# A change to a kernel

A Trainium2 kernel in raw Bass. Each change is traced through the code before it is run; then its result is given, and at the end why.

## The inputs

From the reference program:

~~~python
kernel_name = 'mk_adj_resnorm_d2_adj_r2_4db42d'
_drawn_inputs = setup_inputs
def setup_inputs(seed: int=0):
    np.random.seed(seed)
    _w = jnp.asarray
    def _rec_inputs():
        import jax
        import jax.numpy as jnp
        _gk = jax.random.key(seed)
        x = -0.0002928 + 1 * jax.random.normal(jax.random.fold_in(_gk, 1), (4096, 256), jnp.float32)
        _w = (1.0 + jnp.arange(4096, dtype=jnp.float32)) ** (-0.5)
        _w = _w / _w.mean()
        _pij = jnp.clip(0.00195312 * _w[:, None] * _w[None, :], 0.0, 1.0)
        _a = jax.random.uniform(jax.random.fold_in(_gk, 2), (4096, 4096)) < _pij
        adj = _a.astype(jnp.int32)
        return (x, adj)
    x, adj = _rec_inputs()
    def _L0_gnn_setup():
        import jax, jax.numpy as jnp
        import numpy as np
        EPS = 1e-08
        key = jax.random.key(seed)
        k1, k2, k3 = jax.random.split(key, 3)
        N, IN_DIM, OUT_DIM = (4096, 256, 256)
        h = jax.random.normal(k1, (N, IN_DIM), dtype=jnp.float32)
        adj = jax.random.randint(k2, (N, N), 0, 2, dtype=jnp.int32)
        W = jax.random.normal(k3, (OUT_DIM, IN_DIM), dtype=jnp.float32) * (1.0 / np.sqrt(IN_DIM))
        return {'h': h, 'adj': adj, 'W': W}
    _L0_gnn_all = _L0_gnn_setup()
    _L0_gnn_in = {k: v for k, v in _L0_gnn_all.items() if k in ('W',)}
    del _L0_gnn_all
    def _L1_gnn_setup():
        import jax, jax.numpy as jnp
        import numpy as np
        N, D_IN, D_OUT = (4096, 256, 256)
        key = jax.random.key(seed)
        ks = jax.random.split(key, 8)
        scale_in = 1.0 / np.sqrt(D_IN)
        scale_cat = 1.0 / np.sqrt(2 * D_OUT)
        return {'x': jax.random.normal(ks[0], (N, D_IN), dtype=jnp.float32), 'adj': jax.random.randint(ks[1], (N, N), 0, 2, dtype=jnp.int32), 'W_self': jax.random.uniform(ks[2], (D_IN, D_OUT), jnp.float32, -scale_in, scale_in), 'b_self': jax.random.uniform(ks[3], (D_OUT,), jnp.float32, -scale_in, scale_in), 'W_nb': jax.random.uniform(ks[4], (D_IN, D_OUT), jnp.float32, -scale_in, scale_in), 'b_nb': jax.random.uniform(ks[5], (D_OUT,), jnp.float32, -scale_in, scale_in), 'W_comb': jax.random.uniform(ks[6], (2 * D_OUT, D_OUT), jnp.float32, -scale_cat, scale_cat), 'b_comb': jax.random.uniform(ks[7], (D_OUT,), jnp.float32, -scale_cat, scale_cat)}
    _L1_gnn_all = _L1_gnn_setup()
    _L1_gnn_in = {k: v for k, v in _L1_gnn_all.items() if k in ('W_self', 'b_self', 'W_nb', 'b_nb', 'W_comb', 'b_comb')}
    del _L1_gnn_all
    return {'x': x, 'adj': adj, 'L0_gnn_W': _L0_gnn_in['W'], 'L1_gnn_W_self': _L1_gnn_in['W_self'], 'L1_gnn_b_self': _L1_gnn_in['b_self'], 'L1_gnn_W_nb': _L1_gnn_in['W_nb'], 'L1_gnn_b_nb': _L1_gnn_in['b_nb'], 'L1_gnn_W_comb': _L1_gnn_in['W_comb'], 'L1_gnn_b_comb': _L1_gnn_in['b_comb']}
def setup_inputs(seed=0):
    import zlib
    import numpy as np
    out = dict(_drawn_inputs(seed))
    spreads = {}
    factors = {'L1_gnn_b_self': 6.225, 'L1_gnn_b_nb': 5.271, 'L1_gnn_b_comb': 3.169}
    for name, (base, spread) in spreads.items():
        noise = np.random.default_rng([zlib.crc32(name.encode()), seed]).standard_normal(out[name].shape)
        drawn = base * np.exp(spread * noise) if base else spread * noise
        out[name] = jnp.asarray(drawn.astype(out[name].dtype))
    for name, factor in factors.items():
        out[name] = (out[name] * factor).astype(out[name].dtype)
    return out
~~~

## The kernel

This version passes the check below. Parts that the changes do not touch are left out, as marked.

~~~python
from contextlib import ExitStack
import concourse.bass as bass
from concourse import mybir
F32, F16, F8, I32, U8 = (mybir.dt.float32, mybir.dt.float16, mybir.dt.float8e4, mybir.dt.int32,
                          mybir.dt.uint8)
ALU = mybir.AluOpType
ACT = mybir.ActivationFunctionType
AX = mybir.AxisListType
P = 128
N, D = 4096, 256
KD = D // P
NB = N // P
GB = 4
G = NB // GB
GW = GB * P
NPAIR = G // 2
HW = GW // 2
STEP_TILES = 2 * GB
DIRECT = {0: 0, 1: 1, 4: 2, 5: 3}
TURNED = {2: (0, 0), 3: (0, 1), 6: (1, 0), 7: (1, 1)}
MGROUP0_STEP = 4
AHEAD = 3
AUG = D + 2
COS_EPS = 1e-8
LN_EPS = 1e-5
UNIT_SCALE = 4096.0
PROB_SCALE = 4096.0
FEAT_RANGE = 16384.0
NORM_SCALE = 2048.0
EPS_MATTERS_BELOW = 0.5
def wait(engine, semaphore, value):
    if not (isinstance(value, int) and value <= 0):
        engine.wait_ge(semaphore, value)
def wait_apart(engine, semaphore, value, passed):
    wait(engine, semaphore, value)
    if not isinstance(value, int):
        engine.sem_inc(passed, 1)
def tiles_before(a):
    pairs = sum(G - 1 - k for k in range(a))
    return GB * a + STEP_TILES * pairs, GB * (a + pairs), (GB * a + STEP_TILES * pairs) // 2
class Steps:
    def __init__(self, engine, semaphore, base):
        self.engine, self.semaphore, self.base, self.count = engine, semaphore, base, 0
    def step(self, instruction):
        instruction.then_inc(self.semaphore, 1)
        self.count += 1
        return self.base + self.count
    def join(self, value):
        self.engine.wait_ge(self.semaphore, value)
def gnn_program(nc, xT, x, adjT, w0T, w_selfT, b_self, w_nbT, b_nb, w_comb, b_comb, out):
    mask_spill = nc.dram_tensor("mask_spill", [G, P, NB, GW], U8, kind="Internal").ap()
    x1_spill = nc.dram_tensor("x1_spill", [G, P, GB, D], F32, kind="Internal").ap()
    mix_extremes_dram = nc.dram_tensor("mix_extremes_dram", [P, 2], F32, kind="Internal").ap()
    norm_row_dram = nc.dram_tensor("norm_row_dram", [NB, P], F32, kind="Internal").ap()
# ... lines 55 to 60 left out
    with ctx:
        def sb(name, shape, dt):
            return ctx.enter_context(nc.sbuf_tensor(name, shape, dt))
        def sem(name):
            return ctx.enter_context(nc.semaphore(name))
        big = sb("big", [P, G, GB * (AUG + D) // 2], F32)
        big16 = big[:, :, :].bitcast(F16)
        def wh_of(g):
            return big[:, g, 0:GB * D].rearrange("p (b d) -> p b d", d=D)
        def partial_of(g):
            return big[:, g, 0:GB * (D + 1)].rearrange("p (b d) -> p b d", d=D + 1)
        def x1_hi_of(g):
            return big16[:, g, 0:GB * AUG].rearrange("p (b d) -> p b d", d=AUG)
        def x1_lo_of(g):
            return big16[:, g, GB * AUG:GB * (AUG + D)].rearrange("p (b d) -> p b d", d=D)
        unitT_hi = sb("unitT_hi", [P, KD, N], F16)
        unitT_lo = sb("unitT_lo", [P, KD, N], F16)
# ... lines 78 to 82 left out
        expo = work[:, 0:4 * GW].rearrange("p (r i) -> p r i", r=GB)
        prob = work[:, 4 * GW:8 * GW].rearrange("p (r i) -> p r i", r=GB)
        prob_hi = sb("prob_hi", [P, GB, GW], F16)
        prob_lo = sb("prob_lo", [P, GB, GW], F16)
        adj_sb = sb("adj_sb", [P, 4, 2 * GW], I32)
# ... lines 88 to 93 left out
        norm_bc = mgroup[:, 1, :].bitcast(F32)
# ... lines 95 to 103 left out
        ident = sb("ident", [P, P], F32)
# ... lines 105 to 110 left out
        damp = sb("damp", [P, 2, GW], F32)
# ... lines 112 to 143 left out
        ps = ctx.enter_context(nc.psum_tensor("ps", [P, 8, GW], F32))
        def wh_ps(slot, b):
            return ps[:, 2 * slot + b // 2, (b % 2) * D:(b % 2 + 1) * D]
        def unitT_ps(slot, half):
            return ps[:, 4 + 2 * half + slot, :].bitcast(F16).rearrange("p (k i) -> p k i", k=KD)
        def score_ps(tile):
            return ps[:, tile % 2, :]
        def turned_ps(u, width):
            return ps[:, 2 + u, 0:width]
        def attn_ps(q, width):
            return ps[:, 4 + q, 0:width]
        def agg_ps(q, width):
            return ps[:, (2 + q) % 4, 0:width]
        def tr_ps(slot):
            return ps[:, 6 + slot, :]
        def dense_ps(slot):
            return ps[:, 4 + slot, 0:D]
# ... lines 161 to 194 left out
        flag_ready = sem("flag_ready")
        diag_arg_ready = sem("diag_arg_ready")
        diag_exp_ready = sem("diag_exp_ready")
        feat_ready = sem("feat_ready")
        adj_loaded = [sem(f"adj_loaded{i}") for i in range(4)]
        mask_ready = sem("mask_ready")
        mask_stored = [sem(f"mask_stored{i}") for i in range(4)]
        score_done = sem("score_done")
        score_damped = sem("score_damped")
        exp_ready = sem("exp_ready")
        prob_ready = sem("prob_ready")
        prob_hi_ready = sem("prob_hi_ready")
        prob_lo_ready = sem("prob_lo_ready")
        attn_done = sem("attn_done")
        turned_copied = sem("turned_copied")
        attn_copied = sem("attn_copied")
        xres_loaded = sem("xres_loaded")
        moments_ready = sem("moments_ready")
        rstd_ready = sem("rstd_ready")
# ... lines 214 to 221 left out
        damp_step = sem("damp_step")
# ... lines 223 to 237 left out
        def _(sync):
            def load_xT(g):
                sync.dma_start(xT_sb[:, g % 4], xT_v[:, :, g * GW:(g + 1) * GW]).then_inc(xT_loaded[g % 4], 16)
            sync.dma_start(w0T_sb[:, :, :], w0T.rearrange("(k p) n -> p k n", p=P)).then_inc(w0_loaded, 16)
            for g in range(4):
                load_xT(g)
            def load_direct(a, b, m, slot):
                sync.dma_start(adj_sb[:, slot, :].rearrange("p (s i) -> p s i", s=2),
                               adjT_v[b, :, 2 * m:2 * m + 2, a * GW:(a + 1) * GW]).then_inc(adj_loaded[slot], 16)
            def load_turned(a, b, h, slot):
                sync.dma_start(adj_sb[:, slot, :].rearrange("p (s i) -> p s i", s=GB),
                               adjT_v[a, :, :, bass.ds(b * GW + h * HW, HW)]).then_inc(adj_loaded[slot], 16)
            def load_unit(a, b, m, slot):
                if m % 2 == 0:
                    load_direct(a, b, m // 2, slot)
                else:
                    load_turned(a, b, m // 2, slot)
            def store_direct(a, b, m, slot):
                sync.dma_start(mask_spill[a, :, bass.ds(b * GB + 2 * m, 2), :],
                               mask[:, slot, :].bitcast(U8).rearrange("p (s i) -> p s i", s=2)).then_inc(mask_stored[slot], 16)
            def store_turned(a, b, h, slot):
                sync.dma_start(mask_spill[b, :, a * GB:(a + 1) * GB, h * HW:(h + 1) * HW],
                               mask[:, slot, :].bitcast(U8).rearrange("p (s i) -> p s i", s=GB)).then_inc(mask_stored[slot], 16)
# ... lines 261 to 279 left out
            def diagonal(a):
                t0, _, u0 = tiles_before(a)
                for m in range(2):
                    slot = (u0 + m) % 4
                    if a + 1 < G:
                        sync.wait_ge(prob_ready, t0 + 2 * m + 2)
                        load_unit(a, a + 1, m + 2, slot)
                    sync.wait_ge(mask_ready, u0 + m + 1)
                    store_direct(a, a, m, slot)
# ... lines 289 to 304 left out
            def load_mgroup(ig, slot):
                sync.dma_start(mgroup[:, slot, :].bitcast(U8), mask_spill[ig].rearrange("p b i -> p (b i)")).then_inc(mgroup_loaded[slot], 16)
# ... lines 307 to 330 left out
            def load_xb(ig, q):
                sync.dma_start(xres[:, q, :], x1_spill[ig, :, q, :]).then_inc(xb_loaded[q], 16)
            for q in range(GB):
                load_xb(0, q)
            def finish(ig, slot, last_pair):
                for q in range(GB):
                    wait_apart(sync, y_ready, ig * GB + q + 1, sync_passed)
                    sync.dma_start(out_v[ig * GB + q], rows[:, q, :]).then_inc(y_stored[q], 16)
                    if not (last_pair and slot == 1):
                        load_xb(ig + 1, q)
                if not last_pair:
                    load_mgroup(ig + 2, slot)
# ... lines 343 to 350 left out
        def _(pool):
# ... lines 352 to 363 left out
            def norms(g):
                cols = slice(g * GB, (g + 1) * GB)
                pool.wait_ge(nsq_ready, g + 1)
                pool.tensor_tensor(nsq_safe[:, cols], nsq[:, cols], tiny[:, :], ALU.add).then_inc(pool_step, 1)
                pool.wait_ge(pool_step, g * 3 + 1)
                pool.tensor_tensor(rnorm[:, cols], nsq_safe[:, cols], minus_half[:, :], ALU.pow).then_inc(pool_step, 1)
                pool.wait_ge(pool_step, g * 3 + 2)
                pool.tensor_tensor(norm[:, cols], nsq[:, cols], rnorm[:, cols], ALU.mult).then_inc(pool_step, 1)
                pool.wait_ge(pool_step, g * 3 + 3)
                pool.tensor_tensor(unit_mul[:, cols], rnorm[:, cols], unit_scale[:, :], ALU.mult).then_inc(norm_ready, 1)
# ... lines 374 to 379 left out
            def inv_std(b, q):
                pool.wait_ge(moments_ready, b + 1)
                pool.tensor_tensor(var_eps[:, q:q + 1], meanvar[:, q, 1:2], ln_eps[:, :], ALU.add).then_inc(pool_step, 1)
                pool.wait_ge(pool_step, PHASE0_POOL + 1 + b)
                pool.tensor_tensor(rstd[:, q:q + 1], var_eps[:, q:q + 1], minus_half[:, 0:1], ALU.pow).then_inc(rstd_ready, 1)
# ... lines 385 to 388 left out
        def _(act):
            def squares(g):
                act.wait_ge(wh_copied, g + 1)
                wait(act, nsq_ready, g)
                for b in range(GB):
                    ins = act.activation(rows[:, b, :], wh_of(g)[:, b, :], ACT.Square,
                                         accum_out=nsq[:, g * GB + b:g * GB + b + 1])
                ins.then_inc(nsq_ready, 1)
            def unitT_out(g):
                act.wait_ge(unitT_done, g + 1)
                act.activation(unitT_hi[:, :, g * GW:(g + 1) * GW], unitT_ps(g % 2, 0), ACT.Copy).then_inc(unitT_hi_ready, 1)
            def unit_heads(g):
                act.wait_ge(norm_ready, g + 1)
                wait(act, unitT_done, g - 1)
                for b in range(GB):
                    ins = act.activation(unit[:, g % 2, 0, b, :], wh_of(g)[:, b, :], ACT.Copy,
                                         scale=unit_mul[:, g * GB + b:g * GB + b + 1])
                ins.then_inc(unit_hi_ready, 1)
            squares(0)
            squares(1)
            unit_heads(0)
            def setup_out(n, to, bank, width):
                act.wait_ge(setup_done, n + 1)
                act.wait_ge(nsq_ready, G)
                act.activation(to, ps[:, bank, 0:width], ACT.Copy).then_inc(setup_copied, 1)
            for g in range(1, G):
                if g + 1 < G:
                    squares(g + 1)
                unit_heads(g)
                if g == G - 2:
                    setup_out(0, mixw[:, 0:KD, :].rearrange("p k n -> p (k n)"), 3, KD * D)
                if g == G - 1:
                    setup_out(1, mixw[:, KD:2 * KD, :].rearrange("p k n -> p (k n)"), 1, KD * D)
                unitT_out(g - 1)
            act.wait_ge(flag_ready, 1)
            eps_matters = act.value_load(eps_flag[0:1, 0:1], min_val=0, max_val=1)
            def exponentials(t, f, r, since):
                with act.If(eps_matters == 1):
                    wait_apart(act, score_damped, f + 1, act_passed)
                wait_apart(act, score_done, t + 1, act_passed)
                wait(act, prob_ready, t - since + 1)
                act.activation(expo[:, r, :], score_ps(r), ACT.Exp, scale=1.0 / (UNIT_SCALE * UNIT_SCALE)).then_inc(exp_ready, 1)
            def heads(t, s):
                act.wait_ge(prob_ready, t + 1)
                wait(act, attn_done, t - GB + 1)
                act.activation(prob_hi[:, s, :], prob[:, s, :], ACT.Copy, scale=PROB_SCALE).then_inc(prob_hi_ready, 1)
            def unit_mask(u_slot, s, stored):
                wait_apart(act, mask_stored[u_slot], stored, act_passed)
                act.activation(mask[:, u_slot, :], prob[:, s:s + 2, :].rearrange("p r i -> p (r i)"), ACT.Sign,
                               saturate=False).then_inc(mask_ready, 1)
            def diagonal(a):
                t0, f0, u0 = tiles_before(a)
                exponentials(t0, f0, 0, STEP_TILES)
                if a == 0:
                    unitT_out(G - 1)
                for j in range(GB):
                    if j + 1 < GB:
                        exponentials(t0 + j + 1, f0 + j + 1, j + 1, STEP_TILES if j == 0 else STEP_TILES - 2)
                    heads(t0 + j, j)
                    if j % 2:
                        u = u0 + j // 2
                        unit_mask(u % 4, j - 1, 16 * (u // 4))
            def pair(a, b):
                t0, f0, u0 = (first + more for first, more in zip(tiles_before(a), (GB, GB, 2)))
                n = b - a - 1
                tile = lambda j: n * STEP_TILES + (t0 + j)
                exponentials(tile(0), n * GB + f0, 0, GB)
                exponentials(tile(1), n * GB + (f0 + 1), 1, GB)
                for j in range(STEP_TILES):
                    if j == 2:
                        exponentials(tile(4), n * GB + (f0 + 2), 2, GB + 2)
                    heads(tile(j), j % GB)
                    if j == 3:
                        exponentials(tile(5), n * GB + (f0 + 3), 3, GB + 2)
                    if j % 2:
                        m = j // 2
                        unit_mask((u0 + m) % 4, (j - 1) % GB, n * 16 + 16 * ((u0 + m) // 4))
            for a in range(G):
                diagonal(a)
                if a == 0:
                    setup_out(2, bias_bc[:, :], 3, D)
                    act.wait_ge(diag_arg_ready, 1)
                    act.activation(diag_e[:, :], diag_a[:, :], ACT.Exp).then_inc(diag_exp_ready, 1)
                    pair(0, 1)
                if a < G - 2:
# ... lines 474 to 477 left out
            def mean_and_transposes(b, q):
                slot = q % 2
                act.wait_ge(agg_done, b + 1)
                act.wait_ge(rdeg_ready, b + 1)
                wait(act, tr_done, b - 1)
                act.activation(agg[:, slot, :], agg_ps(q, D), ACT.Copy, scale=rdeg[:, q:q + 1]).then_inc(agg_ready, 1)
                act.wait_ge(tr_done, b + 1)
                wait(act, dense_done, b - 1)
                act.activation(tr_split[:, slot, 0].rearrange("p k i -> p (k i)"), tr_ps(slot), ACT.Copy,
                               scale=NORM_SCALE).then_inc(tr_ready, 1)
            for q in range(GB):
                mean_and_transposes(q, q)
# ... lines 490 to 493 left out
        def _(dve):
            def widen_biases():
                dve.wait_ge(setup_loaded, 16 * 6)
                dve.wait_ge(ones_ready, 2)
                for k in range(2 * KD):
                    ins = dve.tensor_scalar(bias_wide[:, k, :], ones[:, :], bias_col[:, k:k + 1], None, ALU.mult)
                ins.then_inc(bias_wide_ready, 1)
            def copy_wh(g):
                dve.wait_ge(wh_done, g + 1)
                dve.tensor_copy(wh_of(g).rearrange("p (a b) d -> p a (b d)", a=2),
                                ps[:, 2 * (g % 2):2 * (g % 2) + 2, :]).then_inc(wh_copied, 1)
            def unit_tails(g):
                dve.wait_ge(unit_hi_ready, g + 1)
                dve.wait_ge(wh_copied, g + 1)
                for b in range(GB):
                    ins = dve.scalar_tensor_tensor(out=unit[:, g % 2, 1, b, :], in0=wh_of(g)[:, b, :],
                                                   scalar=unit_mul[:, g * GB + b:g * GB + b + 1],
                                                   in1=unit[:, g % 2, 0, b, :], op0=ALU.mult, op1=ALU.subtract)
                ins.then_inc(unit_ready, 1)
            def unitT_out(g):
                dve.wait_ge(unitT_done, g + 1)
                dve.tensor_copy(unitT_lo[:, :, g * GW:(g + 1) * GW], unitT_ps(g % 2, 1)).then_inc(unitT_lo_ready, 1)
# ... lines 516 to 533 left out
            chain.join(chain.step(dve.tensor_scalar(scale_row[0:1, 1:2], scale_row[0:1, 2:3], 1e-30, 1.0 / FEAT_RANGE, ALU.max, ALU.mult)))
            dve.reciprocal(scale_row[0:1, 0:1], scale_row[0:1, 1:2]).then_inc(scale_row_ready, 1)
            chain.join(chain.step(dve.tensor_reduce(scale_row[0:1, 3:4], ps[0:1, 2, P:2 * P], AX.X, ALU.min)))
            dve.tensor_scalar(eps_flag[0:1, :], scale_row[0:1, 3:4], EPS_MATTERS_BELOW, None, ALU.is_lt).then_inc(flag_ready, 1)
# ... lines 538 to 542 left out
            def split_features(g):
                grp = bass.ds(g * GB, GB)
                dve.tensor_scalar(feat_hi[:, grp, 0:D], wh_of(g), scales[:, 0:1], None, ALU.mult).then_inc(feat_hi_step, 1)
                dve.wait_ge(feat_hi_step, g + 1)
                dve.scalar_tensor_tensor(out=feat_lo[:, grp, :], in0=wh_of(g), scalar=scales[:, 0:1],
                                         in1=feat_hi[:, grp, 0:D], op0=ALU.mult, op1=ALU.subtract).then_inc(feat_ready, 1)
# ... lines 549 to 552 left out
            def diagonal_weights():
                chain.join(chain.step(dve.tensor_scalar(diag_b[:, :], nsq[:, :], COS_EPS, None, ALU.add)))
                chain.join(chain.step(dve.reciprocal(diag_w[:, :], diag_b[:, :])))
                dve.tensor_tensor(diag_a[:, :], nsq[:, :], diag_w[:, :], ALU.mult).then_inc(diag_arg_ready, 1)
                dve.wait_ge(diag_loaded, 16)
                chain.join(chain.step(dve.tensor_scalar(diag_b[:, :], adj_diag[:, :], 0.0, -PROB_SCALE, ALU.is_gt, ALU.mult)))
                dve.wait_ge(diag_exp_ready, 1)
                chain.join(chain.step(dve.scalar_tensor_tensor(out=diag_w[:, :], in0=diag_b[:, :], scalar=PROB_SCALE,
                                                               in1=diag_e[:, :], op0=ALU.add, op1=ALU.mult)))
            def weight_extreme(e, op):
                dve.wait_ge(setup_copied, 2)
                dve.tensor_reduce(mix_extremes[:, e:e + 1], mixw[:, :, :].rearrange("p k n -> p (k n)"), AX.X, op).then_inc(mix_extremes_ready, 1)
            def weight_scales():
                dve.wait_ge(mix_extremes_loaded, 16)
                dve.reduce_max(mix_max[:, 0:1], mix_extremes_bc, AX.X)
                chain.join(chain.step(dve.tensor_reduce(mix_max[:, 1:2], mix_extremes_bc, AX.X, ALU.min)))
                chain.join(chain.step(dve.scalar_tensor_tensor(out=mix_max[:, 2:3], in0=mix_max[:, 1:2], scalar=-1.0,
                                                               in1=mix_max[:, 0:1], op0=ALU.mult, op1=ALU.max)))
                chain.join(chain.step(dve.tensor_scalar(mix_scales[:, 1:2], mix_max[:, 2:3], 1e-30, 1.0 / FEAT_RANGE, ALU.max, ALU.mult)))
                dve.tensor_scalar(mix_scales[:, 2:3], mix_scales[:, 1:2], 1.0 / NORM_SCALE, None, ALU.mult)
                chain.join(chain.step(dve.reciprocal(mix_scales[:, 0:1], mix_scales[:, 1:2])))
            def split_weights(part):
                ks = slice(part * KD, (part + 1) * KD)
                chain.join(chain.step(dve.tensor_scalar(mixw_hi[:, ks, :], mixw[:, ks, :], mix_scales[:, 0:1], None, ALU.mult)))
                dve.scalar_tensor_tensor(out=mixw_lo[:, ks, :], in0=mixw[:, ks, :], scalar=mix_scales[:, 0:1],
                                         in1=mixw_hi[:, ks, :], op0=ALU.mult, op1=ALU.subtract).then_inc(mixw_ready, 1)
            def damping(a, jb, t, f, r):
                with dve.If(eps_matters == 1):
                    dve.wait_ge(norm_bc_loaded, 16)
                    dve.wait_ge(score_done, t + 1)
                    n_i = norm_bc[:, a * GW:(a + 1) * GW]
                    n_j = norm[:, bass.ds(jb, 1)]
                    dve.tensor_scalar(damp[:, 0, :], n_i, n_j, COS_EPS, ALU.mult, ALU.add).then_inc(damp_step, 1)
                    dve.wait_ge(damp_step, f * 3 + 1)
                    dve.reciprocal(damp[:, 1, :], damp[:, 0, :]).then_inc(damp_step, 1)
                    dve.wait_ge(damp_step, f * 3 + 2)
                    dve.scalar_tensor_tensor(out=damp[:, 0, :], in0=n_i, scalar=n_j, in1=damp[:, 1, :],
                                             op0=ALU.mult, op1=ALU.mult).then_inc(damp_step, 1)
                    dve.wait_ge(damp_step, f * 3 + 3)
                    dve.tensor_tensor(score_ps(r), score_ps(r), damp[:, 0, :], ALU.mult).then_inc(score_damped, 1)
            def mask_direct(t, f, r, s, u, u_slot, loaded):
                dve.wait_ge(exp_ready, f + 1)
                dve.wait_ge(adj_loaded[u_slot], loaded)
                wait(dve, prob_hi_ready, t - GB + 1)
                wait(dve, mask_ready, u - 1)
                dve.scalar_tensor_tensor(out=prob[:, s, :], in0=adj_sb[:, u_slot, (s % 2) * GW:(s % 2 + 1) * GW], scalar=0.0,
                                         in1=expo[:, r, :], op0=ALU.is_gt, op1=ALU.mult).then_inc(prob_ready, 1)
            def mask_turned(t, s, u, u_slot, loaded):
                dve.wait_ge(score_done, t + 1)
                dve.wait_ge(adj_loaded[u_slot], loaded)
                wait(dve, prob_hi_ready, t - GB + 1)
                wait(dve, mask_ready, u - 1)
                dve.scalar_tensor_tensor(out=prob[:, s, :], in0=adj_sb[:, u_slot, (s % 2) * GW:(s % 2 + 1) * GW], scalar=0.0,
                                         in1=score_ps(s), op0=ALU.is_gt, op1=ALU.mult).then_inc(prob_ready, 1)
            def tails(t, s):
                dve.wait_ge(prob_hi_ready, t + 1)
                dve.wait_ge(prob_ready, t + 1)
                dve.scalar_tensor_tensor(out=prob_lo[:, s, :], in0=prob[:, s, :], scalar=PROB_SCALE, in1=prob_hi[:, s, :],
                                         op0=ALU.mult, op1=ALU.subtract).then_inc(prob_lo_ready, 1)
            def turned_out(a, b, h, t):
                wait_apart(dve, attn_done, t + 1, dve_passed)
                for u in range(2):
                    to = partial_of(b)[:, 2 * h + u, :]
                    if a == 0:
                        ins = dve.tensor_copy(to, turned_ps(u, D + 1))
                    else:
                        ins = dve.tensor_tensor(to, to, turned_ps(u, D + 1), ALU.add)
                    ins.then_inc(turned_copied, 1)
            def attention_out(a, t):
                dve.wait_ge(attn_done, t + 1)
                for q in range(GB):
                    dve.scalar_tensor_tensor(out=summed[:, q, 0:D + 1], in0=feat_hi[:, a * GB + q, 0:D + 1],
                                             scalar=diag_w[:, a * GB + q:a * GB + q + 1], in1=attn_ps(q, D + 1),
                                             op0=ALU.mult, op1=ALU.add).then_inc(attn_copied, 1)
            def softmax_scale(a):
                dve.wait_ge(attn_copied, (a + 1) * GB)
                if a:
                    chain.join(chain.step(dve.tensor_tensor(summed[:, :, 0:D + 1], summed[:, :, 0:D + 1], partial_of(a), ALU.add)))
                chain.join(chain.step(dve.reciprocal(rsum[:, :], summed[:, :, D])))
                chain.join(chain.step(dve.tensor_scalar(rsum_s[:, :], rsum[:, :], scales[:, 1:2], None, ALU.mult)))
            def residual(a, q):
                chain.join(chain.step(dve.scalar_tensor_tensor(
                    out=summed[:, q, 0:D], in0=feat_lo[:, a * GB + q, :], scalar=diag_w[:, a * GB + q:a * GB + q + 1],
                    in1=summed[:, q, 0:D], op0=ALU.mult, op1=ALU.add)))
                if q == 0:
                    dve.wait_ge(xres_loaded, (a + 1) * 16)
                dve.scalar_tensor_tensor(out=summed[:, q, 0:D], in0=summed[:, q, 0:D], scalar=rsum_s[:, q:q + 1],
                                         in1=xres[:, q, :], op0=ALU.mult, op1=ALU.add).then_inc(summed_ready, 1)
            def moments(a, q):
                dve.wait_ge(summed_ready, a * GB + q + 1)
                chain.join(chain.step(dve.bn_stats(stats[:, q, :], summed[:, q, 0:D])))
                dve.bn_aggr(meanvar[:, q, :], stats[:, q, :]).then_inc(moments_ready, 1)
            def normalised(a, q):
                dve.wait_ge(rstd_ready, a * GB + q + 1)
                if q == 0:
                    wait(dve, x1_stored, a * 16)
                    dve.memset(x1_hi_of(a)[:, :, D:D + 1], 1.0).then_inc(x1_ones_ready, 1)
                dve.tensor_scalar(rows[:, q, :], summed[:, q, 0:D], meanvar[:, q, 0:1],
                                  rstd[:, q:q + 1], ALU.subtract, ALU.mult).then_inc(rows_ready, 1)
            def split_x1(a, q):
                dve.wait_ge(rows_ready, a * GB + q + 1)
                chain.join(chain.step(dve.tensor_scalar(x1_hi_of(a)[:, q, 0:D], rows[:, q, :], NORM_SCALE, None, ALU.mult)))
                dve.scalar_tensor_tensor(out=x1_lo_of(a)[:, q, :], in0=rows[:, q, :], scalar=NORM_SCALE,
                                         in1=x1_hi_of(a)[:, q, 0:D], op0=ALU.mult, op1=ALU.subtract).then_inc(x1_ready, 1)
            def norm_work(a):
                pieces = [lambda: softmax_scale(a)]
                for q in range(GB + 1):
                    if q < GB:
                        pieces.append(lambda q=q: residual(a, q))
                        pieces.append(lambda q=q: moments(a, q))
                    if q:
                        pieces.append(lambda q=q: normalised(a, q - 1))
                        pieces.append(lambda q=q: split_x1(a, q - 1))
                return pieces
            def diagonal(a, between):
                t0, f0, u0 = tiles_before(a)
                for j in range(GB):
                    u = u0 + j // 2
                    if j == GB - 1 and a:
                        turned_out(a - 1, G - 1, 1, t0 - 1)
                    damping(a, a * GB + j, t0 + j, f0 + j, j)
                    mask_direct(t0 + j, f0 + j, j, j, u, u % 4, 16 * (u // 4 + 1))
                    if a == 0 and j == 0:
                        unitT_out(G - 1)
                    if j:
                        tails(t0 + j - 1, j - 1)
                    if between and 0 < a < G - 1 and j < GB - 1:
                        between.pop(0)()
                tails(t0 + GB - 1, GB - 1)
            def pair(a, b, first, between):
                t0, f0, u0 = (before + more for before, more in zip(tiles_before(a), (GB, GB, 2)))
                n = b - a - 1
# ... lines 685 to 734 left out
            def invert_degree(b, q):
                dve.wait_ge(agg_done, b + 1)
                wait(dve, agg_ready, b - GB + 1)
                dve.tensor_scalar(deg[:, q:q + 1], agg_ps(q, D + 1)[:, D:D + 1], 1.0, NORM_SCALE,
                                  ALU.max, ALU.mult).then_inc(deg_step, 1)
                dve.wait_ge(deg_step, b + 1)
                dve.reciprocal(rdeg[:, q:q + 1], deg[:, q:q + 1]).then_inc(rdeg_ready, 1)
# ... lines 742 to 756 left out
            def finish(b, ig, q):
                dve.wait_ge(rstd_ready, NB + b + 1)
                wait(dve, y_stored[q], ig * 16)
                dve.tensor_scalar(rows[:, q, :], summed[:, q, 0:D], meanvar[:, q, 0:1], rstd[:, q:q + 1],
                                  ALU.subtract, ALU.mult).then_inc(y_ready, 1)
            dve.wait_ge(setup_copied, 3)
            def layer1_group(ig, first):
                if first:
                    for q in range(GB):
# ... lines 766 to 782 left out
        def _(pe):
            def project(g):
                pe.wait_ge(xT_loaded[g % 4], 16 * (g // 4 + 1))
                wait(pe, wh_copied, g - 1)
                for b in range(GB):
                    for k in range(KD):
                        ins = pe.matmul(wh_ps(g % 2, b), xT_sb[:, g % 4, k, b * P:(b + 1) * P], w0T_sb[:, k, :],
                                        start=(k == 0), stop=(k == KD - 1))
                ins.then_inc(wh_done, 1)
            def turn_units(g):
                pe.wait_ge(unit_ready, g + 1)
                wait(pe, unitT_hi_ready, g - 1)
                wait(pe, unitT_lo_ready, g - 1)
                for half in range(2):
                    for b in range(GB):
                        for k in range(KD):
                            ins = pe.transpose(unitT_ps(g % 2, half)[:, k, b * P:(b + 1) * P],
                                               unit[:, g % 2, half, b, k * P:(k + 1) * P], ident16[:, :])
                ins.then_inc(unitT_done, 1)
            pe.wait_ge(w0_loaded, 16)
            pe.wait_ge(consts_ready, 2)
            for g in range(4):
                project(g)
            for g in range(G - 4):
                turn_units(g)
                project(g + 4)
            turn_units(G - 4)
            def direct_scores(a, jb, t, j):
                wait(pe, prob_ready, t - 1)
                src = bass.ds(jb * P, P)
                tgt = slice(a * GW, (a + 1) * GW)
                for k in range(KD):
                    pe.matmul(score_ps(j), unitT_hi[:, k, src], unitT_lo[:, k, tgt], start=(k == 0), stop=False)
                    pe.matmul(score_ps(j), unitT_hi[:, k, src], unitT_hi[:, k, tgt], start=False, stop=False)
                    ins = pe.matmul(score_ps(j), unitT_lo[:, k, src], unitT_hi[:, k, tgt], start=False, stop=(k == KD - 1))
                ins.then_inc(score_done, 1)
            pe.wait_ge(wh_copied, G)
            pe.wait_ge(unitT_hi_ready, 1)
            pe.wait_ge(unitT_lo_ready, 1)
            direct_scores(0, 0, 0, 0)
            def combine(part, w, bank):
                for h in range(KD):
                    for k in range(KD):
                        ins = pe.matmul(ps[:, bank, h * D:(h + 1) * D], w[:, k, h * P:(h + 1) * P],
                                        w_comb_sb[:, part * KD + k, :], start=(k == 0), stop=(k == KD - 1))
                ins.then_inc(setup_done, 1)
# ... lines 829 to 832 left out
            turn_units(G - 2)
            pe.wait_ge(extremes_ready, 1)
            pe.transpose(ps[0:1, 2, 0:P], extremes[:, 0:1], ident[:, :])
            pe.transpose(ps[0:1, 2, P:2 * P], extremes[:, 1:2], ident[:, :])
            pe.transpose(ps[0:NB, 2, 2 * P:3 * P], norm[:, :], ident[:, :]).then_inc(extremes_turned, 1)
            pe.wait_ge(scale_row_ready, 1)
            pe.wait_ge(norms_copied, 1)
            pe.matmul(ps[:, 2, 3 * P:3 * P + 2], ones[0:1, :], scale_row[0:1, 0:2], start=True, stop=True).then_inc(scales_done, 1)
            pe.wait_ge(setup_copied, 2)
            direct_scores(0, 1, 1, 1)
            turn_units(G - 1)
            pe.wait_ge(bias_wide_ready, 1)
            pe.wait_ge(setup_copied, 1)
            for k in range(2 * KD):
                pe.matmul(ps[:, 3, 0:D], bias_wide[:, k, :], w_comb_sb[:, k, :], start=(k == 0), stop=False)
            pe.matmul(ps[:, 3, 0:D], ones[0:1, :], bias_comb[0:1, :], start=False, stop=True).then_inc(setup_done, 1)
            pe.wait_ge(unitT_hi_ready, G)
            pe.wait_ge(unitT_lo_ready, G)
            pe.wait_ge(scales_ready, 1)
            def turned_scores(t, j, h, qp, f):
                pe.wait_ge(exp_ready, f + 1)
                wait(pe, prob_ready, t - 1)
                for s in range(2):
                    for u in range(2):
                        ins = pe.transpose(score_ps(j)[:, (2 * s + u) * P:(2 * s + u + 1) * P],
                                           expo[:, 2 * h + u, (2 * qp + s) * P:(2 * qp + s + 1) * P], ident[:, :])
                ins.then_inc(score_done, 1)
            def add_up(acc, s, cols, jb, start, stop):
                pe.matmul(acc(D + 1), prob_hi[:, s, cols], feat_hi[:, jb, 0:D + 1], start=start, stop=False)
                pe.matmul(acc(D), prob_hi[:, s, cols], feat_lo[:, jb, :], start=False, stop=False)
                return pe.matmul(acc(D + 1), prob_lo[:, s, cols], feat_hi[:, jb, 0:D + 1], start=False, stop=stop)
            def attend_direct(a, jb, t, s, start, stop):
                pe.wait_ge(prob_lo_ready, t + 1)
                for q in range(GB):
                    if start:
                        wait(pe, attn_copied, (a - 1) * GB + q + 1)
                    ins = add_up(lambda w: attn_ps(q, w), s, slice(q * P, (q + 1) * P), jb, start, stop)
                ins.then_inc(attn_done, 1)
            def attend_turned(a, t, s, qp, copied):
                pe.wait_ge(prob_lo_ready, t + 1)
                if qp == 0:
                    wait(pe, turned_copied, copied)
                for r in range(2):
                    for u in range(2):
                        ins = add_up(lambda w: turned_ps(u, w), s, slice((2 * r + u) * P, (2 * r + u + 1) * P),
                                     a * GB + 2 * qp + r, qp == 0 and r == 0, qp == 1 and r == 1)
                ins.then_inc(attn_done, 1)
            def front(a, b, j):
                t0, f0, _ = tiles_before(a)
                if b is None:
                    direct_scores(a, a * GB + j, t0 + j, j)
                    return
                n = b - a - 1
                t = n * STEP_TILES + (t0 + GB + j)
                if j in DIRECT:
                    direct_scores(a, b * GB + DIRECT[j], t, j)
                else:
                    h, qp = TURNED[j]
                    turned_scores(t, j, h, qp, n * GB + (f0 + GB + 2 * h + 1))
            def ahead(a, b, j, last):
                size = GB if b is None else STEP_TILES
                if j + AHEAD < size:
                    front(a, b, j + AHEAD)
                elif b is None:
                    if a + 1 < G:
                        front(a, a + 1, j + AHEAD - size)
                elif not last:
                    front(a, b + 1, j + AHEAD - size)
                else:
                    front(a + 1, None, j + AHEAD - size)
            def diagonal(a):
                t0 = tiles_before(a)[0]
                if a == 0:
                    pe.wait_ge(feat_ready, 1)
                for j in range(GB):
                    ahead(a, None, j, False)
                    attend_direct(a, a * GB + j, t0 + j, j, j == 0, a == G - 1 and j == GB - 1)
# ... lines 910 to 916 left out
                        pe.wait_ge(setup_copied, 3)
                for j in range(STEP_TILES):
                    ahead(a, b, j, last)
                    t = n * STEP_TILES + (t0 + j)
                    if j in DIRECT:
                        attend_direct(a, b * GB + DIRECT[j], t, j % GB, False, last and j == 5)
                    else:
                        h, qp = TURNED[j]
                        attend_turned(a, t, j % GB, qp, n * 4 + 2 * (halves + h))
            front(0, None, 2)
            for a in range(G):
                diagonal(a)
                if a == 0:
                    pair(0, 1, False)
                if a < G - 2:
                    with pe.Fori(max(a + 1, 2), G - 1) as b:
                        pair(a, b, False)
                if a < G - 1:
                    pair(a, G - 1, True)
            pe.wait_ge(prob_ready, G * NB)
            pe.wait_ge(turned_copied, G * (G - 1) * 2)
            pe.wait_ge(mixw_ready, 2)
            def add_neighbours(slot, q, blocks, tails):
                for jb in blocks:
                    lhsT = mgroup[:, slot, jb * GW + q * P:jb * GW + (q + 1) * P]
                    pe.matmul(agg_ps(q, D + 1), lhsT, x1_hi_of(jb // GB)[:, jb % GB, 0:D + 1], start=(jb == 0), stop=False)
                    ins = pe.matmul(agg_ps(q, D), lhsT, x1_lo_of(jb // GB)[:, jb % GB, :], start=False, stop=(jb == NB - 1))
                    if jb in tails:
                        tails[jb]()
                return ins
            def first_group():
                pe.wait_ge(mgroup_loaded[0], 16)
                for sources in (range(0, G - 2), range(G - 2, G - 1), range(G - 1, G)):
                    for g in sources:
                        pe.wait_ge(x1_ready, (g + 1) * GB)
                        pe.wait_ge(x1_ones_ready, g + 1)
                    for q in range(GB):
                        ins = add_neighbours(0, q, range(sources.start * GB, sources.stop * GB), {})
                        if sources.stop == G:
                            ins.then_inc(agg_done, 1)
                pe.wait_ge(attn_copied, NB)
            def aggregate(pair, b, ig, q, slot, tails):
                if q == 0:
                    pe.wait_ge(mgroup_loaded[slot], pair * 16 + 16)
                wait_apart(pe, agg_ready, b - GB + 1, pe_passed)
                add_neighbours(slot, q, range(NB), tails).then_inc(agg_done, 1)
            def turn(b, ig, q):
                pe.wait_ge(agg_ready, b + 1)
                pe.wait_ge(xb_loaded[q], (ig + 1) * 16)
                wait(pe, tr_ready, b - 1)
                wait(pe, tr_lo_ready, b - 1)
                slot = q % 2
                for k in range(KD):
                    pe.transpose(tr_ps(slot)[:, k * P:(k + 1) * P], xres[:, q, k * P:(k + 1) * P], ident[:, :])
                for k in range(KD):
                    ins = pe.transpose(tr_ps(slot)[:, (KD + k) * P:(KD + k + 1) * P], agg[:, slot, k * P:(k + 1) * P], ident[:, :])
                ins.then_inc(tr_done, 1)
            def dense(b, ig, q):
                pe.wait_ge(tr_ready, b + 1)
                pe.wait_ge(tr_lo_ready, b + 1)
                wait(pe, dense_read, b - 1)
                for k in range(2 * KD):
                    hi, lo = tr_split[:, q % 2, 0, k, :], tr_split[:, q % 2, 1, k, :]
                    pe.matmul(dense_ps(q % 2), hi, mixw_hi[:, k, :], start=(k == 0), stop=False)
                    pe.matmul(dense_ps(q % 2), hi, mixw_lo[:, k, :], start=False, stop=False)
                    ins = pe.matmul(dense_ps(q % 2), lo, mixw_hi[:, k, :], start=False, stop=(k == 2 * KD - 1))
                ins.then_inc(dense_done, 1)
            def spread(*blocks):
                work = [lambda part=part, block=block: part(*block) for block in blocks for part in (turn, dense)]
                return {6 + n * (NB - 8) // len(work): piece for n, piece in enumerate(work)}
# ... lines 987 to 1010 left out
def kernel(x, adj, L0_gnn_W, L1_gnn_W_self, L1_gnn_b_self, L1_gnn_W_nb, L1_gnn_b_nb, L1_gnn_W_comb, L1_gnn_b_comb):
# ... lines 1012 to 1027 left out
    args = [nc.dram_tensor(name, a.shape, mybir.dt.from_np(a.dtype), kind="ExternalInput").ap()
            for name, a in arrays.items()]
    out = nc.dram_tensor("out", (N, D), F32, kind="ExternalOutput").ap()
# ... lines 1031 to 1034 left out
~~~

## The check

Each version is built for the chip and then run in the instruction-level simulator with its race detector on. The run must end, and the outputs must be finite and agree with the reference within bounds. A version can fail by a data race, a semaphore race, a deadlock, NaN or inf, wrong values, a read of memory that it has not written, or a refusal by the build. The simulator fills memory that was never written with NaN and refuses most reads of bytes that still belong to an earlier tile. The race detector takes semaphore waits and drains, with what follows from them, as order. Queue order serves between TensorE's matmuls and transposes, except in the row-tile case below; on another engine it does not order a compute instruction's write after an earlier compute instruction's read, whatever the distance. It also counts as data races, when nothing orders them, two engines on one PSUM bank and 32-partition quadrant, reads included; two matmuls from different row tiles of one tiling mode into one bank and quadrant; and two Pool instructions in which different Q7 cores both read or both write the same 16 partitions, the cores being counted from each operand's start partition. A wait on an engine's compute instruction covers its earlier compute instructions. Most reads of SBUF or PSUM bytes last written under another tensor's name are refused, padding included.

## Change 1, to the kernel above

~~~diff
--- before.py
+++ after.py
@@ -201,6 +201,7 @@
         mask_stored = [sem(f"mask_stored{i}") for i in range(4)]
         score_done = sem("score_done")
         score_damped = sem("score_damped")
+        mirror_done = sem("mirror_done")
         exp_ready = sem("exp_ready")
         prob_ready = sem("prob_ready")
         prob_hi_ready = sem("prob_hi_ready")
@@ -422,12 +423,13 @@
                 unitT_out(g - 1)
             act.wait_ge(flag_ready, 1)
             eps_matters = act.value_load(eps_flag[0:1, 0:1], min_val=0, max_val=1)
-            def exponentials(t, f, r, since):
+            def exponentials(t, f, r, since, first=0):
                 with act.If(eps_matters == 1):
                     wait_apart(act, score_damped, f + 1, act_passed)
                 wait_apart(act, score_done, t + 1, act_passed)
                 wait(act, prob_ready, t - since + 1)
-                act.activation(expo[:, r, :], score_ps(r), ACT.Exp, scale=1.0 / (UNIT_SCALE * UNIT_SCALE)).then_inc(exp_ready, 1)
+                act.activation(expo[:, r, first:], score_ps(r)[:, first:], ACT.Exp,
+                               scale=1.0 / (UNIT_SCALE * UNIT_SCALE)).then_inc(exp_ready, 1)
             def heads(t, s):
                 act.wait_ge(prob_ready, t + 1)
                 wait(act, attn_done, t - GB + 1)
@@ -443,7 +445,7 @@
                     unitT_out(G - 1)
                 for j in range(GB):
                     if j + 1 < GB:
-                        exponentials(t0 + j + 1, f0 + j + 1, j + 1, STEP_TILES if j == 0 else STEP_TILES - 2)
+                        exponentials(t0 + j + 1, f0 + j + 1, j + 1, STEP_TILES if j == 0 else STEP_TILES - 2, (j + 1) * P)
                     heads(t0 + j, j)
                     if j % 2:
                         u = u0 + j // 2
@@ -452,6 +454,7 @@
                 t0, f0, u0 = (first + more for first, more in zip(tiles_before(a), (GB, GB, 2)))
                 n = b - a - 1
                 tile = lambda j: n * STEP_TILES + (t0 + j)
+                act.wait_ge(mirror_done, (a + 1) * (GB - 1))
                 exponentials(tile(0), n * GB + f0, 0, GB)
                 exponentials(tile(1), n * GB + (f0 + 1), 1, GB)
                 for j in range(STEP_TILES):
@@ -576,20 +579,21 @@
                 chain.join(chain.step(dve.tensor_scalar(mixw_hi[:, ks, :], mixw[:, ks, :], mix_scales[:, 0:1], None, ALU.mult)))
                 dve.scalar_tensor_tensor(out=mixw_lo[:, ks, :], in0=mixw[:, ks, :], scalar=mix_scales[:, 0:1],
                                          in1=mixw_hi[:, ks, :], op0=ALU.mult, op1=ALU.subtract).then_inc(mixw_ready, 1)
-            def damping(a, jb, t, f, r):
+            def damping(a, jb, t, f, r, first=0):
                 with dve.If(eps_matters == 1):
                     dve.wait_ge(norm_bc_loaded, 16)
                     dve.wait_ge(score_done, t + 1)
-                    n_i = norm_bc[:, a * GW:(a + 1) * GW]
+                    n_i = norm_bc[:, a * GW + first:(a + 1) * GW]
+                    ratio, inverse = damp[:, 0, first:], damp[:, 1, first:]
                     n_j = norm[:, bass.ds(jb, 1)]
-                    dve.tensor_scalar(damp[:, 0, :], n_i, n_j, COS_EPS, ALU.mult, ALU.add).then_inc(damp_step, 1)
+                    dve.tensor_scalar(ratio, n_i, n_j, COS_EPS, ALU.mult, ALU.add).then_inc(damp_step, 1)
                     dve.wait_ge(damp_step, f * 3 + 1)
-                    dve.reciprocal(damp[:, 1, :], damp[:, 0, :]).then_inc(damp_step, 1)
+                    dve.reciprocal(inverse, ratio).then_inc(damp_step, 1)
                     dve.wait_ge(damp_step, f * 3 + 2)
-                    dve.scalar_tensor_tensor(out=damp[:, 0, :], in0=n_i, scalar=n_j, in1=damp[:, 1, :],
+                    dve.scalar_tensor_tensor(out=ratio, in0=n_i, scalar=n_j, in1=inverse,
                                              op0=ALU.mult, op1=ALU.mult).then_inc(damp_step, 1)
                     dve.wait_ge(damp_step, f * 3 + 3)
-                    dve.tensor_tensor(score_ps(r), score_ps(r), damp[:, 0, :], ALU.mult).then_inc(score_damped, 1)
+                    dve.tensor_tensor(score_ps(r)[:, first:], score_ps(r)[:, first:], ratio, ALU.mult).then_inc(score_damped, 1)
             def mask_direct(t, f, r, s, u, u_slot, loaded):
                 dve.wait_ge(exp_ready, f + 1)
                 dve.wait_ge(adj_loaded[u_slot], loaded)
@@ -597,6 +601,20 @@
                 wait(dve, mask_ready, u - 1)
                 dve.scalar_tensor_tensor(out=prob[:, s, :], in0=adj_sb[:, u_slot, (s % 2) * GW:(s % 2 + 1) * GW], scalar=0.0,
                                          in1=expo[:, r, :], op0=ALU.is_gt, op1=ALU.mult).then_inc(prob_ready, 1)
+            def mask_diagonal(a, t, f, j, u, u_slot, loaded):
+                adj = adj_sb[:, u_slot, (j % 2) * GW:(j % 2 + 1) * GW]
+                first = j * P
+                dve.wait_ge(exp_ready, f + 1)
+                dve.wait_ge(adj_loaded[u_slot], loaded)
+                wait(dve, prob_hi_ready, t - GB + 1)
+                wait(dve, mask_ready, u - 1)
+                ins = dve.scalar_tensor_tensor(out=prob[:, j, first:], in0=adj[:, first:], scalar=0.0,
+                                               in1=expo[:, j, first:], op0=ALU.is_gt, op1=ALU.mult)
+                if j:
+                    dve.wait_ge(mirror_done, a * (GB - 1) + j)
+                    ins = dve.scalar_tensor_tensor(out=prob[:, j, 0:first], in0=adj[:, 0:first], scalar=0.0,
+                                                   in1=score_ps(j)[:, 0:first], op0=ALU.is_gt, op1=ALU.mult)
+                ins.then_inc(prob_ready, 1)
             def mask_turned(t, s, u, u_slot, loaded):
                 dve.wait_ge(score_done, t + 1)
                 dve.wait_ge(adj_loaded[u_slot], loaded)
@@ -670,8 +688,8 @@
                     u = u0 + j // 2
                     if j == GB - 1 and a:
                         turned_out(a - 1, G - 1, 1, t0 - 1)
-                    damping(a, a * GB + j, t0 + j, f0 + j, j)
-                    mask_direct(t0 + j, f0 + j, j, j, u, u % 4, 16 * (u // 4 + 1))
+                    damping(a, a * GB + j, t0 + j, f0 + j, j, j * P)
+                    mask_diagonal(a, t0 + j, f0 + j, j, u, u % 4, 16 * (u // 4 + 1))
                     if a == 0 and j == 0:
                         unitT_out(G - 1)
                     if j:
@@ -807,15 +825,22 @@
                 turn_units(g)
                 project(g + 4)
             turn_units(G - 4)
-            def direct_scores(a, jb, t, j):
+            def direct_scores(a, jb, t, j, first=0):
                 wait(pe, prob_ready, t - 1)
                 src = bass.ds(jb * P, P)
-                tgt = slice(a * GW, (a + 1) * GW)
+                tgt = slice(a * GW + first, (a + 1) * GW)
+                to = score_ps(j)[:, first:]
                 for k in range(KD):
-                    pe.matmul(score_ps(j), unitT_hi[:, k, src], unitT_lo[:, k, tgt], start=(k == 0), stop=False)
-                    pe.matmul(score_ps(j), unitT_hi[:, k, src], unitT_hi[:, k, tgt], start=False, stop=False)
-                    ins = pe.matmul(score_ps(j), unitT_lo[:, k, src], unitT_hi[:, k, tgt], start=False, stop=(k == KD - 1))
+                    pe.matmul(to, unitT_hi[:, k, src], unitT_lo[:, k, tgt], start=(k == 0), stop=False)
+                    pe.matmul(to, unitT_hi[:, k, src], unitT_hi[:, k, tgt], start=False, stop=False)
+                    ins = pe.matmul(to, unitT_lo[:, k, src], unitT_hi[:, k, tgt], start=False, stop=(k == KD - 1))
                 ins.then_inc(score_done, 1)
+            def mirror(a, j):
+                if j:
+                    pe.wait_ge(exp_ready, tiles_before(a)[1] + j + 1)
+                    for r in range(j):
+                        ins = pe.transpose(score_ps(j)[:, r * P:(r + 1) * P], expo[:, r, j * P:(j + 1) * P], ident[:, :])
+                    ins.then_inc(mirror_done, 1)
             pe.wait_ge(wh_copied, G)
             pe.wait_ge(unitT_hi_ready, 1)
             pe.wait_ge(unitT_lo_ready, 1)
@@ -839,7 +864,7 @@
             pe.wait_ge(norms_copied, 1)
             pe.matmul(ps[:, 2, 3 * P:3 * P + 2], ones[0:1, :], scale_row[0:1, 0:2], start=True, stop=True).then_inc(scales_done, 1)
             pe.wait_ge(setup_copied, 2)
-            direct_scores(0, 1, 1, 1)
+            direct_scores(0, 1, 1, 1, P)
             turn_units(G - 1)
             pe.wait_ge(bias_wide_ready, 1)
             pe.wait_ge(setup_copied, 1)
@@ -880,7 +905,9 @@
             def front(a, b, j):
                 t0, f0, _ = tiles_before(a)
                 if b is None:
-                    direct_scores(a, a * GB + j, t0 + j, j)
+                    if j:
+                        mirror(a, j - 1)
+                    direct_scores(a, a * GB + j, t0 + j, j, j * P)
                     return
                 n = b - a - 1
                 t = n * STEP_TILES + (t0 + GB + j)
@@ -894,6 +921,8 @@
                 if j + AHEAD < size:
                     front(a, b, j + AHEAD)
                 elif b is None:
+                    if j + AHEAD == size:
+                        mirror(a, GB - 1)
                     if a + 1 < G:
                         front(a, a + 1, j + AHEAD - size)
                 elif not last:
~~~

### Trace

1. Hunks in order.
 - A new semaphore `mirror_done`.
 - ACT `exponentials` gains `first`, so it reads `score_ps(r)[:, first:]` and writes `expo[:, r, first:]`.
 - ACT `diagonal` passes `(j + 1) * P`.
 - ACT `pair` first waits `mirror_done >= (a + 1) * 3`.
 - DVE `damping` narrows to columns from `first`.
 - New DVE `mask_diagonal` has one product from `expo` and, for j > 0, one from PSUM, with a single `prob_ready` increment. DVE `diagonal` calls it.
 - PE `direct_scores` gains `first`. New `mirror` transposes `expo` blocks into `score_ps(j)[:, 0:j*P]`.
 - The hoisted tile 1 gets `P`. `front` calls `mirror(a, j - 1)` before scores j, and `ahead` calls `mirror(a, 3)` at `j + AHEAD == size`.

2. Values. Tile j has sources in block j on partitions and 512 targets on columns. The mirror for column block r takes `expo[:, r, j * P:(j + 1) * P]`, which has block-r sources on partitions and block-j targets on columns. Transposed, it has block j on partitions and block r on columns. The three products lo·hi, hi·hi and hi·lo are symmetric as a set, and the damping n_i·n_j/(n_i·n_j + eps) is symmetric too. Exp r covers columns from r*128. With j > r, block j lies inside: r=0 has columns 0..511, r=1 has 128..511, r=2 has 256..511. For j=3 the reads are columns 384..511 of rows 0, 1 and 2, all written. Self weights come from `diag_w` separately, and the diagonal block is computed directly.

3. Coverage of unwritten bytes. `mask_diagonal` reads `expo[:, j, first:]`, written by exp j, and `score_ps(j)[:, 0:first]`, written by j transposes of 128 columns. Together they fill all 512 columns of `prob[:, j]`, which heads, tails and the sign read whole. Damping touches only `[first:]`, the part the matmuls wrote. `damp[:, 0, first:]` is written before each read in the same call. Nothing reads an unwritten column.

4. PSUM accumulation bits. `direct_scores` opens with start on k == 0, which clears the bank's bits, and closes with stop before `mirror` of the same tile is issued. The transposes land on columns outside that group, and clearing bits leaves data in place, as the Trainium skill's PSUM page states. Those columns' bits were cleared by the start of this tile's scores, so even a non-clearing transpose would overwrite. The transposes are fp32 into fp32, as in `turned_scores`. Values hold.

5. Bank sharing. Tiles 0..3 use banks 0, 1, 0, 1. Can PE write the mirror while ACT reads the bank? `pe.wait_ge(exp_ready, tiles_before(a)[1] + j + 1)`: for a=0, j=1 this is 2, so exp 1 has finished, and so has the damping before it. For a=1, tiles_before gives f0 = 4*(1+7) = 32, so j=3 waits 36, and exponentials number 32+3 is the 36th. The count agrees.

6. Can DVE still read the previous mirror in that bank? DVE reads tile j's mirror before its `prob_ready`. `direct_scores` of tile t waits `prob_ready >= t - 1`, so tile t-2, the last user of the bank, is masked. Diagonal tile 2 waits t0+1, and the pair's tile 0 waits t0+3, which covers diagonal tile 2 with its PSUM read. Pair tile 1 waits t0+4. At a=0, tile 1 in bank 1 follows `setup_copied` 2. While DVE reads bank j%2, ACT can be at exp j+1 in the other bank; exp j+2 needs scores that wait on this mask. No conflict.

7. DVE reads after `mirror_done >= a * 3 + j`. Increments come for j = 1, 2, 3 on the last transpose of each, so a=0 gives 1, 2, 3 and a=7 gives 22, 23, 24. These match. All increments are from PE in order, so constant thresholds have one meaning, including ACT's repeated wait inside the loop over b.

8. `expo` reuse. Mirror 3 reads rows 0..2. Of pair tile 0's exp, the `prob_ready` wait shows only that diagonal tile 0 is masked, so that wait alone would not cover the PE read. The new `act.wait_ge(mirror_done, (a + 1) * (GB - 1))` precedes it: 3 for a=0, and 21 for a=6. Across pair to diagonal, exp t0+k waits for `score_done` of that tile, later on PE than the pair's turned transposes. The DVE read of `expo` is covered by `prob_ready`, which the second instruction now carries; a wait on it covers the first. The same increment protects `adj_sb` from the next load.

9. Same-engine order on DVE. The two mask writes have disjoint columns of `prob`, and their reads are of data ordered by `exp_ready` and `mirror_done`. `damp` is rewritten for tile j+1 only after `exp_ready` of tile j, and that exp waited for `score_damped` when the flag is set. The integer `adj` with a PSUM `in1` is the form of `mask_turned`, with one PSUM tensor input only.

10. Deadlock at the start. PE issues scores 0 and 1, `turn_units(G - 1)`, then waits `unitT_hi_ready` G and `unitT_lo_ready` G. ACT copies after exp 0, and DVE after mask 0, which has no mirror wait. Then `front(0, None, 2)`: mirror 1 needs exp 1, whose scores are done and whose damping precedes mask 1 on DVE. Mask 1 then passes. Mirror 2 needs exp 2, behind heads 0 only (`prob_ready` 1). Scores 3 need `prob_ready` 2, which mask 1 gives. Attend 0 needs tails 0, issued after mask 1. Mirror 3 needs exp 3, behind heads 1 and sign unit 0; `attn_done` there is t-3, not positive. It runs.

11. Deadlock at a turn, a=1, t0=60. In the last pair, PE at j=7 does mirror(1, 1), scores 62, then attends tile 59. Mirror needs exp 61. ACT before it has heads 59, needing `attn_done` 56, already met by attends up to tile 58, then exp 60. DVE's damping 61 follows mask 60 and the first norm piece, which waits on DVE's own `attn_copied`. Does `turned_out(a - 1, G - 1, 1, t0 - 1)` block it? It waits for `attn_done` 60, yet stands at j == 3, after masks 60..62. Mask 61 needs mirror 1, issued before attend 59; mask 62 needs mirror 2.

12. Mirror(1, 2) in PE's diagonal j=0 follows attend 59, so `turned_out` can then pass, followed by damping 63 and exp 63. Mirror 3 at j=1 waits for that exp. ACT before exp 63 has heads 61 with `attn_done` 58 and the sign of tiles 60 and 61, whose store slot belongs to four units earlier. No circle. The DVE and sync pair bodies are partly left out; printed waits such as `attention_out` concern tile 57, attended at j=5, before mirror 1.

13. Last target group, a=7: `j + AHEAD == size` holds at j=1, so mirror(7, 3) is issued even though no pair follows. j=2 and j=3 issue nothing. `front` handles mirrors 1 and 2, and mirror 0 is empty. Each mirror occurs exactly once. The final `prob_ready` wait G*NB comes after DVE waited for mirror 24, so later reuse of banks 0 and 1 behind it is ordered too.

14. Weighing. Symmetry, counts, banks and queue cycles all close. The riskiest new access is PE's read of `expo` rows 0..2 in mirror 3 against the next pair's exponentials, closed by `act.wait_ge(mirror_done, (a + 1) * (GB - 1))`. The remaining doubt lies in the unseen pair bodies. The forecast is that the version passes.

Verdict before the run: it passes the check (chance of passing: 90 in 100).

### Result

The version passed the check. It also gave the right result on a Trainium2 chip.

## Why change 1 passed

A near version failed with a data race:

~~~text
PsumBankConflict: PSUM bank conflict (core 0): PE WRITE(ps) and the earlier Activation READ(ps) both use PSUM bank 1, partitions 0-31, and nothing orders them: the earlier instruction is Activation instruction #76 and engine PE is only synchronized with Activation instructions through #75.
Prior Instruction I-1197 : ACT Activation wait:S[score_done]>=2 out=[dt.float32@work_set+640:[[4096, 128], [1, 384]]] in=[dt.float32@ps_set+640:[[4096, 128], [1, 384]], 0, 0.00000005960464477539063, 0] func=ActivationFunctionType.Exp  update:S[exp_ready]++1
[cut]
~~~

From that version to this one:

~~~diff
--- before.py
+++ after.py
@@ -838,5 +838,5 @@
             def mirror(a, j):
                 if j:
-                    pe.wait_ge(exp_ready, tiles_before(a)[1] + j)
+                    pe.wait_ge(exp_ready, tiles_before(a)[1] + j + 1)
                     for r in range(j):
                         ins = pe.transpose(score_ps(j)[:, r * P:(r + 1) * P], expo[:, r, j * P:(j + 1) * P], ident[:, :])
@@ -906,6 +906,7 @@
                 t0, f0, _ = tiles_before(a)
                 if b is None:
+                    if j:
+                        mirror(a, j - 1)
                     direct_scores(a, a * GB + j, t0 + j, j, j * P)
-                    mirror(a, j)
                     return
                 n = b - a - 1
@@ -921,4 +922,6 @@
                     front(a, b, j + AHEAD)
                 elif b is None:
+                    if j + AHEAD == size:
+                        mirror(a, GB - 1)
                     if a + 1 < G:
                         front(a, a + 1, j + AHEAD - size)
@@ -950,5 +953,4 @@
                         h, qp = TURNED[j]
                         attend_turned(a, t, j % GB, qp, n * 4 + 2 * (halves + h))
-            mirror(0, 1)
             front(0, None, 2)
             for a in range(G):
~~~

Each mirror writes columns `[0:j*P]` of the bank from which ACT reads columns `[first:]` for the same tile's `Exp`. Disjoint columns do not help: the message and the Trainium skill's PSUM page both count any two engines on one bank and 32-partition quadrant. What keeps it right is `pe.wait_ge(exp_ready, tiles_before(a)[1] + j + 1)`. The exponential of diagonal tile j is number f0 + j + 1, so at a=0, j=1 the value is 2, and PE writes bank 1 only after that read has completed.

The near version waited for `tiles_before(a)[1] + j`, which is 1 there and is met by exponential 0. Its message names the pair: PE WRITE(ps) against Activation #76, waiting `score_done` >= 2, with 384 columns read at `ps_set+640` in bank 1. That is exponential 1. PE was synchronized only through #75, likely the `unitT_out(G - 1)` copy that stands between the two exponentials.

The moved calls place mirror j just before the next tile's scores, and mirror 3 at `j + AHEAD == size`. This gives the longer wait time to be met. The longer wait at the old call site was not run.

DVE's read is held by `dve.wait_ge(mirror_done, a * (GB - 1) + j)`, and `expo` reuse by the ACT wait at the head of `pair`.

The trace in hindsight. The forecast was right. Step 5 decided it: it counted the wait as 2 at a=0, j=1 and as 36 at a=1, j=3, exactly the threshold that the near version had one too low. Recounted, tiles_before(1) gives 60, 32 and 30; `mirror_done` ends at 24; the ACT wait is 3 for a=0 and 21 for a=6; tiles total 256. Step 14 ranked the `expo` reuse as riskiest, while the near run failed at the bank that step 5 closes. Step 12 rested partly on the left-out DVE and sync pair bodies, and the pass settles that doubt for the paths that the simulator ran on these inputs; the chip run also gave the right result.

To carry over. When PE gets a second write into a PSUM bank that another engine has just read, count the semaphore wait so that it covers that same tile's read, even where the columns are disjoint.
